# FFN slice hand-off: PSUM bank release split between the Vector and Scalar engines, and the high-part copy of the Gelu slices moved to the Scalar engine

A Trainium2 kernel in raw Bass, reviewed for correctness before it was run.

## The reference

~~~python
import numpy as np
import jax
import jax.numpy as jnp
def _softmax(x, axis=-1):
    return jax.nn.softmax(x, axis=axis)
def _gelu(x):
    return jax.nn.gelu(x, approximate=True)
def _silu(x):
    return jax.nn.silu(x)
def _sigmoid(x):
    return jax.nn.sigmoid(x)
def _layernorm(x, axis=-1, eps=1e-05):
    m = jnp.mean(x, axis=axis, keepdims=True)
    v = jnp.var(x, axis=axis, keepdims=True)
    return (x - m) / jnp.sqrt(v + eps)
def _scatter_add(tgt, idx, src, axis=0):
    return tgt.at[idx].add(src)
def _segment_sum(src, seg, n):
    return jax.ops.segment_sum(src, seg, n)
kernel_name = 'mk_hybrid_d1_jaxref_r4_762c19'
def setup_inputs(seed: int=0):
    np.random.seed(seed)
    _w = jnp.asarray
    def _L0_attn_a_setup():
        import jax, jax.numpy as jnp
        import numpy as np
        from jax import lax
        D_MODEL = 256
        D_STATE = 64
        HEADDIM = 64
        EXPAND = 2
        D_INNER = EXPAND * D_MODEL
        NHEADS = D_INNER // HEADDIM
        ROPE_FRACTION = min(0.5, HEADDIM / D_STATE)
        ROPE_DIM = int(ROPE_FRACTION * D_STATE)
        key = jax.random.key(seed)
        ks = jax.random.split(key, 8)
        B, L = (2, 512)
        d_in_proj = 2 * D_INNER + 2 * D_STATE + NHEADS
        x = jax.random.normal(ks[0], (B, L, D_MODEL), dtype=jnp.float32)
        W_in = jax.random.normal(ks[1], (D_MODEL, d_in_proj), dtype=jnp.float32) * 0.02
        W_out = jax.random.normal(ks[2], (D_INNER, D_MODEL), dtype=jnp.float32) * 0.02
        dt_bias = jax.random.normal(ks[3], (NHEADS,), dtype=jnp.float32) * 0.1
        A_log = jnp.log(jax.random.uniform(ks[4], (NHEADS,), minval=1.0, maxval=16.0, dtype=jnp.float32))
        D_skip = jnp.ones((NHEADS,), dtype=jnp.float32)
        norm_weight = jnp.ones((D_INNER,), dtype=jnp.float32)
        return {'x': x, 'W_in': W_in, 'W_out': W_out, 'dt_bias': dt_bias, 'A_log': A_log, 'D_skip': D_skip, 'norm_weight': norm_weight}
    _L0_attn_a_in = _L0_attn_a_setup()
    def _L0_attn_b_setup():
        import jax, jax.numpy as jnp
        import numpy as np
        B, L, D, H = (2, 256, 256, 8)
        HD = D // H
        def _deltanet(x, Wq, Wk, Wv, Wb, ln_w, ln_b):
            Bb, Ll, Dd = x.shape
            q = (x @ Wq).reshape(Bb, Ll, H, HD)
            k = (x @ Wk).reshape(Bb, Ll, H, HD)
            k = k / jnp.maximum(jnp.linalg.norm(k, axis=-1, keepdims=True), 1e-12)
            v = jax.nn.silu(x @ Wv).reshape(Bb, Ll, H, HD)
            beta = jax.nn.sigmoid(x @ Wb)
            qs = jnp.moveaxis(q, 1, 0)
            ks_ = jnp.moveaxis(k, 1, 0)
            vs = jnp.moveaxis(v, 1, 0)
            bs = jnp.moveaxis(beta, 1, 0)
            def step(S, inp):
                qt, kt, vt, bt = inp
                Sk = jnp.einsum('bhk,bhkv->bhv', kt, S)
                S = S + jnp.einsum('bh,bhk,bhv->bhkv', bt, kt, vt - Sk)
                ot = jnp.einsum('bhk,bhkv->bhv', qt, S)
                return (S, ot)
            S0 = jnp.zeros((Bb, H, HD, HD), x.dtype)
            _, os_ = jax.lax.scan(step, S0, (qs, ks_, vs, bs))
            o = jnp.moveaxis(os_, 0, 1).reshape(Bb, Ll, Dd)
            mu = jnp.mean(o, axis=-1, keepdims=True)
            var = jnp.var(o, axis=-1, keepdims=True)
            return (o - mu) / jnp.sqrt(var + 1e-05) * ln_w + ln_b
        key = jax.random.key(seed)
        ks = jax.random.split(key, 5)
        s = 1.0 / np.sqrt(D)
        x = jax.random.normal(ks[0], (B, L, D), jnp.float32)
        Wq = jax.random.uniform(ks[1], (D, D), jnp.float32, -s, s)
        Wk = jax.random.uniform(ks[2], (D, D), jnp.float32, -s, s)
        Wv = jax.random.uniform(ks[3], (D, D), jnp.float32, -s, s)
        Wb = jax.random.uniform(ks[4], (D, H), jnp.float32, -s, s)
        ln_w = jnp.ones((D,), jnp.float32)
        ln_b = jnp.zeros((D,), jnp.float32)
        return {'x': x, 'Wq': Wq, 'Wk': Wk, 'Wv': Wv, 'Wb': Wb, 'ln_w': ln_w, 'ln_b': ln_b}
    _L0_attn_b_in = _L0_attn_b_setup()
    def _L0_ffn_setup():
        import jax, jax.numpy as jnp
        import numpy as np
        D_IN, D_HID = (256, 1024)
        def _ternary(key, shape):
            return jax.random.randint(key, shape, -1, 2).astype(jnp.float32)
        def _tlin(x, w, s):
            return jnp.einsum('bsi,oi->bso', x, w) * s
        key = jax.random.key(seed)
        ks = jax.random.split(key, 12)
        inv = lambda fan: 1.0 / np.sqrt(fan).astype(np.float32)
        return {'x': jax.random.normal(ks[0], (4, 512, D_IN), dtype=jnp.float32), 'w1_w': _ternary(ks[1], (D_HID, D_IN)), 'w1_s': jax.random.uniform(ks[2], (D_HID,), dtype=jnp.float32) * inv(D_IN), 'w2_w': _ternary(ks[3], (D_HID, D_IN)), 'w2_s': jax.random.uniform(ks[4], (D_HID,), dtype=jnp.float32) * inv(D_IN), 'h1_w': _ternary(ks[5], (D_HID, D_HID)), 'h1_s': jax.random.uniform(ks[6], (D_HID,), dtype=jnp.float32) * inv(D_HID), 'h2_w': _ternary(ks[7], (D_HID, D_HID)), 'h2_s': jax.random.uniform(ks[8], (D_HID,), dtype=jnp.float32) * inv(D_HID), 'w3_w': _ternary(ks[9], (D_IN, D_HID)), 'w3_s': jax.random.uniform(ks[10], (D_IN,), dtype=jnp.float32) * inv(D_HID)}
    _L0_ffn_in = _L0_ffn_setup()
    _d = {'L0_attn_a_x': _L0_attn_a_in['x'], 'L0_attn_a_W_in': _L0_attn_a_in['W_in'], 'L0_attn_a_W_out': _L0_attn_a_in['W_out'], 'L0_attn_a_dt_bias': _L0_attn_a_in['dt_bias'], 'L0_attn_a_A_log': _L0_attn_a_in['A_log'], 'L0_attn_a_D_skip': _L0_attn_a_in['D_skip'], 'L0_attn_a_norm_weight': _L0_attn_a_in['norm_weight'], 'L0_attn_b_Wq': _L0_attn_b_in['Wq'], 'L0_attn_b_Wk': _L0_attn_b_in['Wk'], 'L0_attn_b_Wv': _L0_attn_b_in['Wv'], 'L0_attn_b_Wb': _L0_attn_b_in['Wb'], 'L0_attn_b_ln_w': _L0_attn_b_in['ln_w'], 'L0_attn_b_ln_b': _L0_attn_b_in['ln_b'], 'L0_ffn_w1_w': _L0_ffn_in['w1_w'], 'L0_ffn_w1_s': _L0_ffn_in['w1_s'], 'L0_ffn_w2_w': _L0_ffn_in['w2_w'], 'L0_ffn_w2_s': _L0_ffn_in['w2_s'], 'L0_ffn_h1_w': _L0_ffn_in['h1_w'], 'L0_ffn_h1_s': _L0_ffn_in['h1_s'], 'L0_ffn_h2_w': _L0_ffn_in['h2_w'], 'L0_ffn_h2_s': _L0_ffn_in['h2_s'], 'L0_ffn_w3_w': _L0_ffn_in['w3_w'], 'L0_ffn_w3_s': _L0_ffn_in['w3_s']}
    _x0 = _d['L0_attn_a_x']
    _d['L0_attn_a_x'] = jax.random.normal(jax.random.fold_in(jax.random.key(seed), 1), (8, 512, 256), dtype=_x0.dtype)
    del _x0
    return _d
def reference(L0_attn_a_x, L0_attn_a_W_in, L0_attn_a_W_out, L0_attn_a_dt_bias, L0_attn_a_A_log, L0_attn_a_D_skip, L0_attn_a_norm_weight, L0_attn_b_Wq, L0_attn_b_Wk, L0_attn_b_Wv, L0_attn_b_Wb, L0_attn_b_ln_w, L0_attn_b_ln_b, L0_ffn_w1_w, L0_ffn_w1_s, L0_ffn_w2_w, L0_ffn_w2_s, L0_ffn_h1_w, L0_ffn_h1_s, L0_ffn_h2_w, L0_ffn_h2_s, L0_ffn_w3_w, L0_ffn_w3_s):
    def _L0_attn_a_ref(x, W_in, W_out, dt_bias, A_log, D_skip, norm_weight):
        import jax, jax.numpy as jnp
        import numpy as np
        from jax import lax
        D_MODEL = 256
        D_STATE = 64
        HEADDIM = 64
        EXPAND = 2
        D_INNER = EXPAND * D_MODEL
        NHEADS = D_INNER // HEADDIM
        ROPE_FRACTION = min(0.5, HEADDIM / D_STATE)
        ROPE_DIM = int(ROPE_FRACTION * D_STATE)
        Bsz, L, _ = x.shape
        H, P, N = (NHEADS, HEADDIM, D_STATE)
        pairs = ROPE_DIM // 2
        zxbcdt = x @ W_in
        z = zxbcdt[..., :D_INNER]
        xs = zxbcdt[..., D_INNER:2 * D_INNER].reshape(Bsz, L, H, P)
        Bm = zxbcdt[..., 2 * D_INNER:2 * D_INNER + N]
        Cm = zxbcdt[..., 2 * D_INNER + N:2 * D_INNER + 2 * N]
        dt = jax.nn.softplus(zxbcdt[..., 2 * D_INNER + 2 * N:] + dt_bias)
        decay = jnp.exp(-jnp.exp(A_log) * dt)
        inv_freq = 1.0 / 10000.0 ** (jnp.arange(pairs, dtype=jnp.float32) / pairs)
        angle = dt[..., None] * inv_freq
        cos, sin = (jnp.cos(angle), jnp.sin(angle))
        def step(h, inp):
            dt_t, dec_t, B_t, C_t, x_t, cos_t, sin_t = inp
            hr = h[:, :, :ROPE_DIM, :].reshape(Bsz, H, pairs, 2, P)
            h1, h2 = (hr[..., 0, :], hr[..., 1, :])
            c, s = (cos_t[..., None], sin_t[..., None])
            rot = jnp.stack([c * h1 - s * h2, s * h1 + c * h2], axis=-2)
            h_rot = jnp.concatenate([rot.reshape(Bsz, H, ROPE_DIM, P), h[:, :, ROPE_DIM:, :]], axis=2)
            h_new = dec_t[..., None, None] * h_rot + dt_t[..., None, None] * B_t[:, None, :, None] * x_t[:, :, None, :]
            y_t = jnp.einsum('bhnp,bn->bhp', h_new, C_t)
            return (h_new, y_t)
        h0 = jnp.zeros((Bsz, H, N, P), x.dtype)
        lfirst = lambda a: jnp.moveaxis(a, 1, 0)
        inputs = (lfirst(dt), lfirst(decay), lfirst(Bm), lfirst(Cm), lfirst(xs), lfirst(cos), lfirst(sin))
        _, ys = lax.scan(step, h0, inputs)
        y = jnp.moveaxis(ys, 0, 1) + D_skip[None, None, :, None] * xs
        y = y.reshape(Bsz, L, D_INNER)
        y = y * jax.nn.silu(z)
        y = y * lax.rsqrt(jnp.mean(y * y, axis=-1, keepdims=True) + 1e-05) * norm_weight
        return y @ W_out
    def _L0_attn_b_ref(x, Wq, Wk, Wv, Wb, ln_w, ln_b):
        import jax, jax.numpy as jnp
        import numpy as np
        B, L, D, H = (2, 256, 256, 8)
        HD = D // H
        def _deltanet(x, Wq, Wk, Wv, Wb, ln_w, ln_b):
            Bb, Ll, Dd = x.shape
            q = (x @ Wq).reshape(Bb, Ll, H, HD)
            k = (x @ Wk).reshape(Bb, Ll, H, HD)
            k = k / jnp.maximum(jnp.linalg.norm(k, axis=-1, keepdims=True), 1e-12)
            v = jax.nn.silu(x @ Wv).reshape(Bb, Ll, H, HD)
            beta = jax.nn.sigmoid(x @ Wb)
            qs = jnp.moveaxis(q, 1, 0)
            ks_ = jnp.moveaxis(k, 1, 0)
            vs = jnp.moveaxis(v, 1, 0)
            bs = jnp.moveaxis(beta, 1, 0)
            def step(S, inp):
                qt, kt, vt, bt = inp
                Sk = jnp.einsum('bhk,bhkv->bhv', kt, S)
                S = S + jnp.einsum('bh,bhk,bhv->bhkv', bt, kt, vt - Sk)
                ot = jnp.einsum('bhk,bhkv->bhv', qt, S)
                return (S, ot)
            S0 = jnp.zeros((Bb, H, HD, HD), x.dtype)
            _, os_ = jax.lax.scan(step, S0, (qs, ks_, vs, bs))
            o = jnp.moveaxis(os_, 0, 1).reshape(Bb, Ll, Dd)
            mu = jnp.mean(o, axis=-1, keepdims=True)
            var = jnp.var(o, axis=-1, keepdims=True)
            return (o - mu) / jnp.sqrt(var + 1e-05) * ln_w + ln_b
        return _deltanet(x, Wq, Wk, Wv, Wb, ln_w, ln_b)
    def _L0_ffn_ref(x, w1_w, w1_s, w2_w, w2_s, h1_w, h1_s, h2_w, h2_s, w3_w, w3_s):
        import jax, jax.numpy as jnp
        import numpy as np
        D_IN, D_HID = (256, 1024)
        def _ternary(key, shape):
            return jax.random.randint(key, shape, -1, 2).astype(jnp.float32)
        def _tlin(x, w, s):
            return jnp.einsum('bsi,oi->bso', x, w) * s
        h = jax.nn.silu(_tlin(x, w1_w, w1_s)) * _tlin(x, w2_w, w2_s)
        h = jax.nn.gelu(_tlin(h, h1_w, h1_s), approximate=False)
        h = jax.nn.gelu(_tlin(h, h2_w, h2_s), approximate=False)
        return _tlin(h, w3_w, w3_s)
    x = L0_attn_a_x
    x = x + _L0_attn_a_ref(_layernorm(x, axis=-1), L0_attn_a_W_in, L0_attn_a_W_out, L0_attn_a_dt_bias, L0_attn_a_A_log, L0_attn_a_D_skip, L0_attn_a_norm_weight)
    x = x + _L0_ffn_ref(_layernorm(x, axis=-1), L0_ffn_w1_w, L0_ffn_w1_s, L0_ffn_w2_w, L0_ffn_w2_s, L0_ffn_h1_w, L0_ffn_h1_s, L0_ffn_h2_w, L0_ffn_h2_s, L0_ffn_w3_w, L0_ffn_w3_s)
    x = x + _L0_attn_b_ref(_layernorm(x, axis=-1), L0_attn_b_Wq, L0_attn_b_Wk, L0_attn_b_Wv, L0_attn_b_Wb, L0_attn_b_ln_w, L0_attn_b_ln_b)
    x = x + _L0_ffn_ref(_layernorm(x, axis=-1), L0_ffn_w1_w, L0_ffn_w1_s, L0_ffn_w2_w, L0_ffn_w2_s, L0_ffn_h1_w, L0_ffn_h1_s, L0_ffn_h2_w, L0_ffn_h2_s, L0_ffn_w3_w, L0_ffn_w3_s)
    return x
_drawn_inputs = setup_inputs
def setup_inputs(seed=0):
    import zlib
    import numpy as np
    out = dict(_drawn_inputs(seed))
    spreads = {'L0_attn_a_D_skip': (1.0, 0.2),
     'L0_attn_a_norm_weight': (1.0, 0.2),
     'L0_attn_b_ln_w': (1.0, 0.2),
     'L0_attn_b_ln_b': (0.0, 0.1)}
    factors = {}
    for name, (base, spread) in spreads.items():
        noise = np.random.default_rng([zlib.crc32(name.encode()), seed]).standard_normal(out[name].shape)
        drawn = base * np.exp(spread * noise) if base else spread * noise
        out[name] = jnp.asarray(drawn.astype(out[name].dtype))
    for name, factor in factors.items():
        out[name] = (out[name] * factor).astype(out[name].dtype)
    return out
~~~

## The kernel before

This version passed the check below.

Parts that the change does not touch are left out, as marked.

~~~python
from contextlib import ExitStack
import concourse.bass as bass
from concourse import mybir
F32 = mybir.dt.float32
F32R = mybir.dt.float32r
BF16 = mybir.dt.bfloat16
ALU = mybir.AluOpType
ACT = mybir.ActivationFunctionType
AX = mybir.AxisListType
P = 128
B, L, D = 8, 512, 256
NT = L // P
SLOTS = 3
EPS = 1e-5
H, HP, N = 8, 64, 64
DI = H * HP
PAIRS = 16
W_IN = 2 * DI + 2 * N + H
DH, HD = 8, 32
BLK = 32
NB = P // BLK
G = 2
W_QKVB = 3 * D + DH
HID = 1024
KT = HID // P
TOK = 256
UNITS = L // TOK
SLICES = KT + KT // 2 + KT // 2 + 1 + 1
HSLICES = KT + KT // 2 + KT // 2
SSM_STEPS = 8
# ... lines 31 to 33 left out
U_AHEAD, WT_AHEAD = 3, 5
# ... lines 35 to 49 left out
SSM_PLAN = spread([1, 4, 8.7, 3, 2, 3, 1, 0] * NT)
DELTA_PLAN = spread([2.8, 4, 2, 2, 1] * NT + [1] * 8 + [1] * (SUB_STEPS - 9) + [6] + [2, 1] + ([1.2, 1.2] * NB + [2]) * NT)
assert sum(SSM_PLAN) == sum(DELTA_PLAN) == UNITS * SLICES
PI = 3.141592653589793
TWO_PI_HI = 6.28125
TWO_PI_LO = 2 * PI - TWO_PI_HI
MAGIC = 1.5 * 2.0 ** 23
PI_SAFE = 3.1415925
FAR = 30000.0
# ... lines 59 to 73 left out
class Steps:
    def __init__(self, steps):
        self.steps = steps
        self.next = next(steps, None)
    def before(self, position):
        while self.next is not None and self.next < position:
            self.next = next(self.steps, None)
# ... lines 81 to 93 left out
def hybrid_kernel(nc, x_in, w_in, w_out, dt_bias, a_log, d_skip, norm_w, wqkvb, ln_w, ln_b,
                  w1, w1s, w2, w2s, h1, h1s, h2, h2s, w3, w3s, a_scr, t_scr, out):
    with ExitStack() as ctx:
        def sb(name, shape, dt=F32):
            return ctx.enter_context(nc.sbuf_tensor(name, shape, dt))
        def sem(name):
            return ctx.enter_context(nc.semaphore(name))
# ... lines 101 to 153 left out
        with ExitStack() as ssm:
            def sa(name, shape, dt=F32):
                return ssm.enter_context(nc.sbuf_tensor(name, shape, dt))
# ... lines 157 to 193 left out
        with ExitStack() as dl:
            def sd(name, shape, dt=F32):
                return dl.enter_context(nc.sbuf_tensor(name, shape, dt))
# ... lines 197 to 209 left out
            with ExitStack() as d1:
                def s1_(name, shape):
                    return d1.enter_context(nc.sbuf_tensor(name, shape, F32))
# ... lines 213 to 221 left out
            with ExitStack() as d2:
                def s2_(name, shape):
                    return d2.enter_context(nc.sbuf_tensor(name, shape, F32))
                au = s2_("au", [P, BLK, BLK])
                prod = s2_("prod", [P, BLK * BLK])
            with ExitStack() as d3:
                def s3_(name, shape):
                    return d3.enter_context(nc.sbuf_tensor(name, shape, F32))
# ... lines 230 to 237 left out
        F = [ctx.enter_context(nc.psum_tensor(f"F{i}", [P, 512], F32)) for i in range(4)]
        Q = [ctx.enter_context(nc.psum_tensor(f"Q{i}", [P, 512], F32)) for i in range(4)]
# ... lines 240 to 250 left out
        a_stats, a_rstd = Signal(sem("a_stats"), 1), Signal(sem("a_rstd"), 1)
        d_stats, d_rstd = Signal(sem("d_stats"), UNITS), Signal(sem("d_rstd"), UNITS)
        f_stats, f_rstd = Signal(sem("f_stats"), UNITS), Signal(sem("f_rstd"), UNITS)
        a_xn = Signal(sem("a_xn"), NT)
        a_xTp = Signal(sem("a_xTp"), NT)
# ... lines 256 to 269 left out
        a_hat = Signal(sem("a_hat"), NT)
        a_hatT = Signal(sem("a_hatT"), NT)
        a_bT = Signal(sem("a_bT"), NT)
        a_cT = Signal(sem("a_cT"), NT)
        a_score = Signal(sem("a_score"), NT)
        a_pm = Signal(sem("a_pm"), NT)
        a_wx = Signal(sem("a_wx"), NT)
        a_y = Signal(sem("a_y"), NT)
        a_yv = Signal(sem("a_yv"), NT)
        a_ysq = Signal(sem("a_ysq"), NT)
        a_yr = Signal(sem("a_yr"), NT)
        a_yTp = Signal(sem("a_yTp"), NT)
        a_yT = Signal(sem("a_yT"), NT)
        a_out = Signal(sem("a_out"), NT)
        a_res = Signal(sem("a_res"), NT)
        a_clear = Signal(sem("a_clear"), 1)
        f_xn = Signal(sem("f_xn"), UNITS)
        f_ps = Signal(sem("f_ps"), UNITS * SLICES, 1)
        f_free = Signal(sem("f_free"), UNITS * SLICES, 4 + 1)
        f_xhi = Signal(sem("f_xhi"), UNITS)
        f_xlo = Signal(sem("f_xlo"), UNITS)
        f_act = Signal(sem("f_act"), UNITS * HSLICES)
        f_hi = Signal(sem("f_hi"), UNITS * HSLICES)
        f_lo = Signal(sem("f_lo"), UNITS * HSLICES, 2)
        d_clear = Signal(sem("d_clear"), 2)
        d_xn = Signal(sem("d_xn"), NT)
        d_xTp = Signal(sem("d_xTp"), NT)
        d_xT = Signal(sem("d_xT"), NT)
        d_proj = Signal(sem("d_proj"), NT)
        d_q = Signal(sem("d_q"), NT)
        d_qkv = Signal(sem("d_qkv"), NT)
        d_ss = Signal(sem("d_ss"), NT)
        d_rn = Signal(sem("d_rn"), NT)
        d_kn = Signal(sem("d_kn"), NT)
        d_beta = Signal(sem("d_beta"), NT)
        d_bm = Signal(sem("d_bm"), NT)
        d_kqT = Signal(sem("d_kqT"), NT)
        d_kqc = Signal(sem("d_kqc"), NT)
        d_padA = Signal(sem("d_padA"), NT)
        d_padV = Signal(sem("d_padV"), NT)
        d_pad2A = Signal(sem("d_pad2A"), NT)
# ... lines 311 to 338 left out
        def uw_step(t):
            return D20 + D2_STEPS * (t - 1) + U_AHEAD if t else D20 - 2
        def wt_step(t):
            return D20 + D2_STEPS * (t - 1) + WT_AHEAD if t else D20 - 1
        block = ctx.enter_context(nc.Block())
        def ffn_dst(j):
            if j < KT:
                return hA_hi[:, j:j + 1, :], hA_lo[:, j:j + 1, :], 1
# ... lines 347 to 350 left out
            return hA_hi[:, k:k + 2, :], hA_lo[:, k:k + 2, :], 2
        XT_SLICE, W3_SLICE = HSLICES, HSLICES + 1
        def bank_of(s):
            return F[(s + 1) % 4]
        @block.sync
        def _(sp):
# ... lines 357 to 365 left out
            def x_dram(ap, b):
                return ap[:, b] if isinstance(b, int) else ap[:, bass.ds(b, 1)].squeeze(1)
            def x_slot(b):
                return x_sb[:, b % SLOTS] if isinstance(b, int) else x_sb[:, bass.ds(sp.snap(b % SLOTS), 1)].squeeze(1)
            def load(b):
                sp.dma_start(x_slot(b), x_dram(x_v, b)).then_inc(x_loaded.handle, 16)
# ... lines 372 to 390 left out
                                     t_load[t, c]).then_inc(d_tbd.handle, 16)
            sp.wait_ge(x_loaded.handle, 16)
            load(1)
            with sp.Fori(1, B - 1) as b:
                sp.wait_ge(x_loaded.handle, x_loaded.at(b, 16))
                sp.wait_ge(x_stored.handle, x_stored.at(b - 2, 16))
                load(b + 1)
                delta(b - 1)
                store(b - 1)
            delta(B - 2)
            delta(B - 1)
            store(B - 2)
            store(B - 1)
            sp.wait_ge(x_stored.handle, x_stored.credit + 16 * B)
        @block.gpsimd
        def _(pool):
            own = Own(pool, pool_own)
            pool.sem_inc(x_stored.handle, x_stored.credit)
            pool.sem_inc(f_free.handle, 4)
            pool.sem_inc(f_lo.handle, f_lo.credit)
            def select(out_, in_, pattern, op, fill, mult, base=0):
                own(pool.affine_select(out=out_, in_=in_, pattern=pattern, compare_op=op, fill=fill,
                                       base=base, channel_multiplier=mult))
            own(pool.memset(ones[:], 1.0))
            own(pool.memset(far_i[:], FAR))
            own(pool.memset(past[:], 1.0))
            own(pool.memset(half_pi[:], PI / 2))
            own(pool.memset(neg_half[:], -0.5))
            own(pool.memset(bdmask[:], 1.0))
            for i in range(PAIRS):
                own(pool.memset(freq[:, i:i + 1], float(1.0 / 10000.0 ** (i / PAIRS))))
            select(ident[:], ones[:], [[-1, P]], ALU.is_equal, 0.0, 1)
            select(far_i[:], far_i[:], [[-1, P]], ALU.is_equal, 0.0, 1)
            select(tri[:], ones[:], [[1, P]], ALU.is_ge, 0.0, -1)
            select(stri[:], ones[:], [[-1, P]], ALU.is_gt, 0.0, 1)
            select(past[:], past[:], [[0, 4], [-1, P]], ALU.is_gt, 0.0, 1)
            for c in range(NB):
# ... lines 428 to 430 left out
                select(bdmask[s], bdmask[s], [[1, 4]], ALU.is_equal, 0.0, 0, base=-c)
            pool.sem_inc(const_done, 1)
            pool.wait_ge(w_dma, 16 * 13)
            for dst, src in ((w1_sb, w1), (w2_sb, w2), (h1_sb, h1), (h2_sb, h2), (w3_sb, w3)):
                pool.dma_start(dst[:], src.rearrange("(k p) o -> p k o", p=P)).then_inc(wr_dma, 16)
            def rsqrt(ready, value, dst, var, src, done):
                pool.wait_ge(ready.handle, value)
                pool.sem_inc(pool_gate, 1)
                own(pool.tensor_scalar(var, src, EPS, None, ALU.add))
                pool.tensor_tensor(dst, var, neg_half[:, 0:dst.shape[1]], ALU.pow).then_inc(done.handle, 1)
            def rsqrt_delta(p_seq, u):
                s = slice(2 * u, 2 * u + 2)
                rsqrt(d_stats, d_stats.at(p_seq, u + 1), drstd[:, s], dve2[:, s], dmv2[:, s, 1], d_rstd)
            def rsqrt_ssm(b):
                rsqrt(a_stats, a_stats.at(b, 1), rstd[:], ve[:], mv[:, :, 1], a_rstd)
            def rsqrt_ffn(p, u):
                s = slice(2 * u, 2 * u + 2)
                rsqrt(f_stats, f_stats.at(p, u + 1), frstd[:, s], fve[:, s], fmv[:, s, 1], f_rstd)
            def ffn(p, b, final):
                for u in range(UNITS):
                    for j in range(HSLICES):
                        yield u * SLICES + j + 0.5
                        n = u * HSLICES + j
                        pool.wait_ge(f_hi.handle, f_hi.at(p, n + 1))
                        hi, lo, w = ffn_dst(j)
                        pool.tensor_tensor(lo, hid[:, n % 2, 0:w, :], hi.bitcast(F32),
                                           ALU.subtract).then_inc(f_lo.handle, 1)
                    yield u * SLICES + W3_SLICE + 0.5
                    if not final:
                        rsqrt_delta(b, u)
            def ssm_stage(b, p):
                yield 0
                own(pool.memset(cT[:], 0.0))
                own(pool.memset(hst[:], 0.0))
                own(pool.memset(phase[:], 0.0))
                pool.sem_inc(a_clear.handle, 1)
                for t in range(NT):
                    yield SSM_STEPS * t + 2
                    pool.wait_ge(a_zx.handle, a_zx.at(b, t + 1))
                    pool.wait_ge(a_sumc.handle, a_sumc.at(b, t + 1))
                    pool.tensor_tensor(xdt[:], xs[:], bcast(dta[:, 0, :], 2, HP), ALU.mult)
                    pool.tensor_tensor(xD[:], xs[:], bcast(d_row[:], 2, HP), ALU.mult)
# ... lines 473 to 476 left out
                    pool.wait_ge(a_ysq.handle, a_ysq.at(b, t + 1))
                    pool.sem_inc(pool_gate, 1)
                    own(pool.tensor_scalar(yve[:], yss[:], 1.0 / DI, EPS, ALU.mult, ALU.add))
                    pool.tensor_tensor(yrstd[:], yve[:], neg_half[:, 0:1], ALU.pow).then_inc(a_yr.handle, 1)
# ... lines 481 to 483 left out
            def delta_stage(b, p, next_ssm=True):
# ... lines 485 to 487 left out
                own(pool.affine_select(out=ti[:], in_=ti[:], pattern=[[1, BLK], [-1, BLK]],
                                       compare_op=ALU.not_equal, fill=1.0, base=0, channel_multiplier=0))
                pool.sem_inc(d_clear.handle, 1)
                for t in range(NT):
                    yield D1_STEPS * t + 1
# ... lines 493 to 498 left out
                pool.wait_ge(d_inv.handle, d_inv.at(b, 1))
                pool.sem_inc(pool_gate, 1)
                own(pool.memset(tbd[:], 0.0))
                own(pool.memset(sbd[:], 0.0))
                own(pool.memset(pbd[:], 0.0))
                pool.sem_inc(d_clear.handle, 1)
                for t in range(NT):
                    yield D20 + D2_STEPS * t
                    if t:
                        pool.wait_ge(d_o.handle, d_o.at(b, t))
                        pool.sem_inc(pool_gate, 1)
                    own(pool.memset(pool_pad[:], 0.0))
                    for c in range(NB):
                        s = slice(BLK * c, BLK * (c + 1))
                        own(pool.tensor_copy(pbd[s, :, s], pc[s, t]))
                    pool.sem_inc(d_pbd.handle, 1)
                    if t == 2:
                        rsqrt_ffn(p, 0)
# ... lines 517 to 535 left out
        def _(act):
# ... lines 537 to 541 left out
            def xt_high(p, s):
                act.wait_ge(f_ps.handle, f_ps.at(p, s + 1))
                act.copy(xf_hi[:].rearrange("p t k n -> p (t k n)"), bank_of(s)[:]).then_inc(f_xhi.handle, 1)
            def ffn(p, b, more=True):
                for u in range(UNITS):
                    s0 = u * SLICES
                    for j in range(HSLICES):
                        n = u * HSLICES + j
                        s = s0 + j
                        yield s + 0.5
                        act.wait_ge(f_ps.handle, f_ps.at(p, s + 1))
                        act.wait_ge(f_lo.handle, f_lo.at(p, n - 1))
                        ps = bank_of(s)
                        if j < KT:
                            act.activation(gate[:, n % 2, :], ps[:, 0:TOK], ACT.Silu,
                                           scale=s1_sb[:, j:j + 1]).then_inc(f_act.handle, 1)
                            continue
                        scales, k = (sh1_sb, 2 * (j - KT)) if j < KT + KT // 2 else (sh2_sb, 2 * (j - KT - KT // 2))
                        act.activation(hid[:, n % 2, 0, :], ps[:, 0:TOK], ACT.Gelu, scale=scales[:, k:k + 1])
                        act.activation(hid[:, n % 2, 1, :], ps[:, TOK:2 * TOK], ACT.Gelu,
                                       scale=scales[:, k + 1:k + 2]).then_inc(f_act.handle, 1)
                    yield s0 + XT_SLICE + 0.5
                    if u + 1 < UNITS or more:
                        xt_high(p, s0 + XT_SLICE)
            def ssm_stage(b, p):
                for t in range(NT):
                    yield SSM_STEPS * t
                    act.wait_ge(a_xTp.handle, a_xTp.at(b, t + 1))
                    act.copy(xT[:].rearrange("p k n -> p (k n)"), Q[0][:, 0:D]).then_inc(a_xT.handle, 1)
                    yield SSM_STEPS * t + 1
                    nc.scalar.preload_act_table_set("natural_log_exp_and_others")
                    act.wait_ge(a_dtv.handle, a_dtv.at(b, t + 1))
                    own(act.activation(dtab[:], dtv[:], ACT.Abs))
                    own(act.activation(dte[:], dtab[:], ACT.Exp, scale=-1.0))
                    act.activation(dtl[:], dte[:], ACT.Ln, bias=1.0).then_inc(a_soft.handle, 1)
                    act.copy(bc[:].rearrange("p k n -> p (k n)"), Q[3][:, 0:2 * N])
                    act.copy(xs[:].rearrange("p k n -> p (k n)"), Q[2][:])
                    own(act.activation(sz[:], Q[1][:], ACT.Silu))
                    act.sem_inc(a_zx.handle, 1)
                    act.copy(hat[:, :, :, 2 * PAIRS:N], bcast(bc[:, :, 2 * PAIRS:N], 2, H)).then_inc(a_flat.handle, 1)
                    yield SSM_STEPS * t + 2
                    act.wait_ge(a_ang.handle, a_ang.at(b, t + 1))
                    own(act.activation(anga[:], angr[:], ACT.Abs))
                    act.activation(sinT[:], angr[:], ACT.Sin)
                    act.activation(cosT[:], anga[:], ACT.Sin, scale=-1.0, bias=half_pi[:]).then_inc(a_trig.handle, 1)
                    nc.scalar.preload_act_table_set("natural_log_exp_and_others")
                    act.activation(decays[:].rearrange("p k h -> p (k h)"), sums[:, 16:40], ACT.Exp,
                                   scale=-1.0).then_inc(a_dec.handle, 1)
                    act.wait_ge(a_segp.handle, a_segp.at(b, t + 1))
                    act.activation(seg[:, 0:4, :].rearrange("p h t -> p (h t)"), Q[1][:], ACT.Exp, scale=-1.0)
                    act.activation(seg[:, 4:8, :].rearrange("p h t -> p (h t)"), Q[2][:], ACT.Exp,
                                   scale=-1.0).then_inc(a_exp.handle, 1)
                    yield SSM_STEPS * t + 3
                    act.wait_ge(a_hatT.handle, a_hatT.at(b, t + 1))
                    act.copy(bT[:].rearrange("p k n -> p (k n)"), Q[3][:]).then_inc(a_bT.handle, 1)
                    yield SSM_STEPS * t + 5
                    act.wait_ge(a_yv.handle, a_yv.at(b, t + 1))
# ... lines 599 to 602 left out
                    act.wait_ge(a_yTp.handle, a_yTp.at(b, t + 1))
                    act.copy(yT[:].rearrange("p k n -> p (k n)"), Q[3][:]).then_inc(a_yT.handle, 1)
            def pads(g, t):
                for h in range(2):
                    s = slice(HD * h, HD * (h + 1))
                    act.copy(kqpad[s, 0, h, :], kT[s, g])
                    last = act.copy(kqpad[s, 1, h, :], qT[s, t, g])
                return last
            def delta_stage(b, p, next_ssm=True):
                for t in range(NT):
                    yield D1_STEPS * t
                    act.wait_ge(d_xTp.handle, d_xTp.at(b, t + 1))
                    act.copy(xTd[:].rearrange("p k n -> p (k n)"), Q[0][:, 0:D]).then_inc(d_xT.handle, 1)
                    yield D1_STEPS * t + 1
                    act.wait_ge(d_proj.handle, d_proj.at(b, t + 1))
                    act.activation(ksq[:].rearrange("p h d -> p (h d)"), Q[1][:, D:2 * D], ACT.Square)
                    act.copy(k_sb[:].rearrange("p h d -> p (h d)"), Q[1][:, D:2 * D])
                    act.activation(sig[:], Q[2][:, 0:D + DH], ACT.Tanh, scale=0.5).then_inc(d_qkv.handle, 1)
                    if t:
                        act.wait_ge(d_ast.handle, d_ast.at(b, t * NB * 16))
                    act.copy(q_sb[:], Q[1][:, 0:D]).then_inc(d_q.handle, 1)
                    yield D1_STEPS * t + 2
                    act.wait_ge(d_kqT.handle, d_kqT.at(b, t + 1))
                    act.copy(qT[:, t].rearrange("p g n -> p (g n)"), Q[3][:, 0:D])
                    own(act.copy(kT[:].rearrange("p g n -> p (g n)"), Q[3][:, D:2 * D]))
                    act.sem_inc(d_kqc.handle, 1)
                    pads(0, t).then_inc(d_padA.handle, 1)
                    yield D1_STEPS * t + 3
                    act.wait_ge(d_gram.handle, d_gram.at(b, 2 * t + 1))
                    pads(1, t).then_inc(d_pad2A.handle, 1)
                for t in range(NT):
                    yield uw_step(t)
                    act.wait_ge(d_uwp.handle, d_uwp.at(b, t + 1))
                    uwp = Q[1][:].rearrange("p (h k d) -> p k h d", h=DH, k=2)
                    act.copy(w_sb[:], uwp[:, 1])
                    act.copy(u_sb[t % 2], uwp[:, 0]).then_inc(d_uwc.handle, 1)
                    yield wt_step(t)
                    act.wait_ge(d_wTp.handle, d_wTp.at(b, t + 1))
                    act.copy(wT[t % 2].rearrange("p g n -> p (g n)"), Q[1][:, 0:D]).then_inc(d_wT.handle, 1)
            own.restart()
            alone(ssm_stage(0, 0))
# ... lines 644 to 654 left out
        def _(dve):
            own = Own(dve, dve_own)
            dve.wait_ge(w_dma, 16 * 13)
            for k in range(4):
                last = dve.tensor_scalar(wout_sb[:, k, :], wout_sb[:, k, :], nw_sb[:, k:k + 1], None, ALU.mult)
            last.then_inc(wout_done, 1)
            dve.wait_ge(const_done, 1)
            dve.wait_ge(arow_done, 1)
            def x_slot(b):
                if isinstance(b, int):
                    return x_sb[:, b % SLOTS]
                return x_sb[:, bass.ds(dve.snap(b % SLOTS), 1)].squeeze(1)
            def ssm_stats(b):
# ... lines 668 to 674 left out
                last.then_inc(a_stats.handle, 1)
            def unit_stats(x, t, means, done):
                for i in range(2):
                    last = dve.bn_stats(fbst[:, i, :], x[:, t + i, :])
                own(last)
                for i in range(2):
                    last = dve.bn_aggr(means[:, t + i, :], fbst[:, i, :])
                last.then_inc(done.handle, 1)
            def normed(dst, x, t, mean, dev):
                return dve.tensor_scalar(dst, x[:, t, :], mean[:, t, 0:1], dev[:, t:t + 1],
                                         ALU.subtract, ALU.mult)
            def norm_unit(p, x, u):
                dve.wait_ge(f_rstd.handle, f_rstd.at(p, u + 1))
                normed(xnf[:, 0, :], x, 2 * u, fmv, frstd)
                normed(xnf[:, 1, :], x, 2 * u + 1, fmv, frstd).then_inc(f_xn.handle, 1)
            def xt_low(p, s, p_to, u):
                dve.wait_ge(f_xhi.handle, f_xhi.at(p_to, u + 1))
                dve.tensor_tensor(xf_lo[:].rearrange("p t k n -> p (t k n)"), bank_of(s)[:],
                                  xf_hi[:].rearrange("p t k n -> p (t k n)").bitcast(F32),
                                  ALU.subtract).then_inc(f_xlo.handle, 1)
                dve.wait_ge(f_xlo.handle, f_xlo.at(p_to, u + 1))
                dve.sem_inc(f_free.handle, 1)
            def ffn(p, b, final, b_next=None):
                x = x_slot(b)
                for u in range(UNITS):
                    s0 = u * SLICES
                    for j in range(HSLICES):
                        n = u * HSLICES + j
                        s = s0 + j
                        yield s + 0.5
                        dve.wait_ge(f_act.handle, f_act.at(p, n + 1))
                        hi, lo, w = ffn_dst(j)
                        if j < KT:
                            dve.wait_ge(f_lo.handle, f_lo.at(p, n - 1))
                            own(dve.scalar_tensor_tensor(hid[:, n % 2, 0, :], bank_of(s)[:, TOK:2 * TOK],
                                                         s2_sb[:, j:j + 1], gate[:, n % 2, :],
                                                         ALU.mult, ALU.mult))
                        dve.sem_inc(f_free.handle, 1)
                        dve.tensor_copy(hi, hid[:, n % 2, 0:w, :]).then_inc(f_hi.handle, 1)
                        if j == HSLICES - 2:
                            if u + 1 < UNITS:
                                norm_unit(p, x, u + 1)
                            elif b_next is not None:
                                norm_unit(p + 1, x_slot(b_next), 0)
                    s = s0 + XT_SLICE
                    yield s + 0.5
                    if u + 1 < UNITS:
                        xt_low(p, s, p, u + 1)
                    elif b_next is not None:
                        xt_low(p, s, p + 1, 0)
                    else:
                        dve.sem_inc(f_free.handle, 1)
                    s = s0 + W3_SLICE
                    yield s + 0.5
                    dve.wait_ge(f_ps.handle, f_ps.at(p, s + 1))
                    o = bank_of(s)[:].rearrange("p (t d) -> p t d", t=2)
                    own(dve.tensor_tensor(hid[:, 0], o, bcast(w3s_row[:], 1, 2), ALU.mult))
                    dve.sem_inc(f_free.handle, 1)
                    xu = x[:, 2 * u:2 * u + 2, :]
                    own(dve.tensor_tensor(xu, xu, hid[:, 0], ALU.add))
                    if not final:
                        unit_stats(x, 2 * u, dmv2, d_stats)
                if final:
                    dve.sem_inc(x_final.handle, 1)
            def ssm_stage(b, p):
                yield 0
                x = x_slot(b)
                for t in range(NT):
                    yield SSM_STEPS * t
                    if t == 0:
                        dve.wait_ge(a_rstd.handle, a_rstd.at(b, 1))
                        normed(xn[:], x, t, mv, rstd).then_inc(a_xn.handle, 1)
                        dve.wait_ge(a_clear.handle, a_clear.at(b, 1))
                    yield SSM_STEPS * t + 1
                    dve.wait_ge(a_proj.handle, a_proj.at(b, t + 1))
                    dve.tensor_tensor(dtv[:], Q[3][:, 2 * N:2 * N + H], bias_row[:], ALU.add).then_inc(a_dtv.handle, 1)
# ... lines 751 to 757 left out
                    own(dve.tensor_copy(sums[:], Q[0][:, 0:40]))
                    dve.sem_inc(a_sumc.handle, 1)
                    own(dve.tensor_tensor(ang[:], bcast(sums[:, 0:16].rearrange("p (k h) -> p k h", k=2), 3, PAIRS),
                                          freq[:].unsqueeze(1).unsqueeze(1).broadcast_to([P, 2, H, PAIRS]), ALU.mult))
                    own(dve.tensor_tensor(ang[:], ang[:], bcast(phase[:], 1, 2), ALU.add))
                    own(dve.tensor_scalar(angk[:], ang[:], 1.0 / (2 * PI), MAGIC, ALU.mult, ALU.add))
                    own(dve.tensor_scalar(angk[:], angk[:], MAGIC, None, ALU.subtract))
                    own(dve.scalar_tensor_tensor(ang[:], angk[:], -TWO_PI_HI, ang[:], ALU.mult, ALU.add))
                    own(dve.scalar_tensor_tensor(ang[:], angk[:], -TWO_PI_LO, ang[:], ALU.mult, ALU.add))
# ... lines 767 to 809 left out
                    own(dve.scalar_tensor_tensor(x[:, t, :], Q[2][:, 0:D], yrstd[:], x[:, t, :],
                                                 ALU.mult, ALU.add))
                    dve.sem_inc(a_res.handle, 1)
                    if t % 2:
                        unit_stats(x, t - 1, fmv, f_stats)
# ... lines 815 to 820 left out
            def delta_stage(b, p, next_ssm=True):
                yield 0
                x = x_slot(b)
                for t in range(NT):
                    yield D1_STEPS * t
                    if t == 0:
                        dve.wait_ge(d_rstd.handle, d_rstd.at(b, UNITS))
                        normed(xnd[:], x, t, dmv2, drstd).then_inc(d_xn.handle, 1)
                        dve.wait_ge(d_clear.handle, d_clear.at(b, 1))
                    yield D1_STEPS * t + 1
                    dve.wait_ge(d_qkv.handle, d_qkv.at(b, t + 1))
                    own(dve.tensor_reduce(srow[:], ksq[:], AX.X, ALU.add))
                    dve.tensor_scalar(srow[:], srow[:], 1e-24, None, ALU.max).then_inc(d_ss.handle, 1)
                    own(dve.tensor_scalar(sig[:], sig[:], 0.5, 0.5, ALU.mult, ALU.add))
                    dve.sem_inc(d_beta.handle, 1)
# ... lines 836 to 857 left out
                    own(dve.tensor_tensor(pc[:, t].rearrange("p (g h) i -> p g h i", g=G), gram[:, 1],
                                          umask[:].unsqueeze(1).unsqueeze(1).broadcast_to([P, G, 4, BLK]), ALU.mult))
                    dve.sem_inc(d_pc.handle, 1)
                for i in range(1, BLK):
                    yield SUB0 + (i - 1) // 2
# ... lines 863 to 866 left out
                    own(dve.tensor_reduce(ti[:, 0:i, i], pr, AX.X, ALU.add, negate=True))
                dve.sem_inc(d_inv.handle, 1)
                def normed_o(t):
                    dve.wait_ge(d_ors.handle, d_ors.at(b, t + 1))
                    own(dve.tensor_scalar(on[:], Q[2][:, 0:D], dmv[:, 0:1], drs[:], ALU.subtract, ALU.mult))
                    dve.sem_inc(d_done.handle, 1)
                    own(dve.tensor_tensor(on[:], on[:], lnw_row[:], ALU.mult))
                    own(dve.tensor_tensor(on[:], on[:], lnb_row[:], ALU.add))
# ... lines 875 to 909 left out
            ssm_stats(1)
            norm_unit(0, x_slot(0), 0)
            xt_low(0, -1, 0, 0)
            window(ssm_stage(1, 1), ffn(0, 0, False, 1), SSM_PLAN)
            with dve.Fori(1, B - 1) as b:
                own.restart()
                window(delta_stage(b - 1, 2 * b), ffn(2 * b - 1, b, False, b - 1), DELTA_PLAN)
                window(ssm_stage(b + 1, 2 * b + 1), ffn(2 * b, b - 1, True, b + 1), SSM_PLAN)
            own.restart()
            window(delta_stage(B - 2, 2 * B - 2, False), ffn(2 * B - 3, B - 1, False, B - 2), DELTA_PLAN)
            window(delta_stage(B - 1, 2 * B - 1, False), ffn(2 * B - 2, B - 2, True, B - 1), DELTA_PLAN)
            alone(ffn(2 * B - 1, B - 1, True))
        @block.tensor
        def _(pe):
            pe.wait_ge(w_dma, 16 * 13)
            pe.wait_ge(const_done, 1)
            pe.wait_ge(wout_done, 1)
            def bank(p, s):
                pe.wait_ge(f_free.handle, f_free.at(p, s - 3))
                return bank_of(s)
            def xt(p, s, p_to, u):
                pe.wait_ge(f_xn.handle, f_xn.at(p_to, u + 1))
                ps = bank(p, s)
                for t in range(2):
                    for k in range(2):
                        o = (2 * t + k) * P
                        last = pe.transpose(ps[:, o:o + P], xnf[:, t, k * P:(k + 1) * P], ident[:])
                last.then_inc(f_ps.handle, 1)
            def ffn(p, b, more=True):
                for u in range(UNITS):
                    s0 = u * SLICES
                    n0 = u * HSLICES
                    for j in range(KT):
                        yield s0 + j
                        if j == 0:
                            pe.wait_ge(f_xlo.handle, f_xlo.at(p, u + 1))
                        ps = bank(p, s0 + j)
                        for i, w in enumerate((w1_sb, w2_sb)):
                            for k in range(2):
                                for part in (xf_hi, xf_lo):
                                    last = pe.matmul(ps[:, i * TOK:(i + 1) * TOK].rearrange("p (t n) -> p t n", t=2),
                                                     w[:, k, j * P:(j + 1) * P], part[:, :, k, :],
                                                     start=(k == 0 and part is xf_hi), stop=(k == 1 and part is xf_lo))
                        last.then_inc(f_ps.handle, 1)
                    for layer, (w, src) in enumerate(((h1_sb, (hA_hi, hA_lo)), (h2_sb, (hB_hi, hB_lo)))):
                        for j in range(KT // 2):
                            s = s0 + KT + layer * (KT // 2) + j
                            yield s
                            ps = bank(p, s)
                            for ks in (range(KT - 2), range(KT - 2, KT)):
                                for i in range(2):
                                    o = (2 * j + i) * P
                                    for k in ks:
                                        if j == 0 and i == 0:
                                            done = k + 1 if layer == 0 else KT + k // 2 + 1
                                            pe.wait_ge(f_lo.handle, f_lo.at(p, n0 + done))
                                        for part in src:
                                            last = pe.matmul(ps[:, i * TOK:(i + 1) * TOK], w[:, k, o:o + P],
                                                             part[:, k, :], start=(i == 0 and k == 0 and part is src[0]),
                                                             stop=(i == 1 and k == KT - 1 and part is src[1]),
                                                             skip_group_check=True)
                                    if ks.start == 0 and i == 0:
                                        yield s + 0.5
                            last.then_inc(f_ps.handle, 1)
                    yield s0 + XT_SLICE
                    if u + 1 < UNITS:
                        xt(p, s0 + XT_SLICE, p, u + 1)
                    elif more:
                        xt(p, s0 + XT_SLICE, p + 1, 0)
                    yield s0 + W3_SLICE
                    ps = bank(p, s0 + W3_SLICE)
                    for t in range(2):
                        if t:
                            yield s0 + W3_SLICE + 0.5
                        for k in range(KT):
                            if t == 0:
                                pe.wait_ge(f_lo.handle, f_lo.at(p, n0 + KT + KT // 2 + k // 2 + 1))
                            for part in (hA_hi, hA_lo):
                                last = pe.matmul(ps[:, t * D:(t + 1) * D], part[:, k, t * P:(t + 1) * P], w3_sb[:, k, :],
                                                 start=(k == 0 and part is hA_hi), stop=(k == KT - 1 and part is hA_lo))
                    last.then_inc(f_ps.handle, 1 if u + 1 < UNITS or more else 2)
            def ssm_stage(b, p):
                for t in range(NT):
# ... lines 993 to 1173 left out
def kernel(**inputs):
# ... lines 1175 to 1205 left out
    args = [nc.dram_tensor(f"{k}_dram", v.shape, F32, kind="ExternalInput").ap() for k, v in arrays.items()]
    a_scr = nc.dram_tensor("a_scr", (NT, NB, DH, BLK, BLK), F32, kind="Internal").ap()
    t_scr = nc.dram_tensor("t_scr", (NT, NB, DH, BLK, BLK), F32, kind="Internal").ap()
    out = nc.dram_tensor("out_dram", (B * L, D), F32, kind="ExternalOutput").ap()
# ... lines 1210 to 1213 left out
~~~

## The change

The Gelu slices of the FFN need nothing from VectorE except a rounding copy and a bank release, so both move to ScalarE, which already produces the values. The single release counter `f_free` becomes `f_freeV` (gate, transpose and W3 slices, from VectorE) and `f_freeA` (Gelu slices, from ScalarE). `bank()` on TensorE works out which slice last held the bank and waits on the matching counter. `f_act`, `f_hi` and the new `f_hiA` then count only the slices of their own kind, which takes VectorE out of the second half of each unit.

~~~diff
--- before.py
+++ after.py
@@ -284,13 +284,15 @@
         a_res = Signal(sem("a_res"), NT)
         a_clear = Signal(sem("a_clear"), 1)
         f_xn = Signal(sem("f_xn"), UNITS)
         f_ps = Signal(sem("f_ps"), UNITS * SLICES, 1)
-        f_free = Signal(sem("f_free"), UNITS * SLICES, 4 + 1)
+        f_freeV = Signal(sem("f_freeV"), UNITS * (KT + 2), 1)
+        f_freeA = Signal(sem("f_freeA"), UNITS * KT)
         f_xhi = Signal(sem("f_xhi"), UNITS)
         f_xlo = Signal(sem("f_xlo"), UNITS)
-        f_act = Signal(sem("f_act"), UNITS * HSLICES)
-        f_hi = Signal(sem("f_hi"), UNITS * HSLICES)
+        f_act = Signal(sem("f_act"), UNITS * KT)
+        f_hi = Signal(sem("f_hi"), UNITS * KT)
+        f_hiA = Signal(sem("f_hiA"), UNITS * KT)
         f_lo = Signal(sem("f_lo"), UNITS * HSLICES, 2)
         d_clear = Signal(sem("d_clear"), 2)
         d_xn = Signal(sem("d_xn"), NT)
         d_xTp = Signal(sem("d_xTp"), NT)
@@ -405,9 +407,8 @@
         @block.gpsimd
         def _(pool):
             own = Own(pool, pool_own)
             pool.sem_inc(x_stored.handle, x_stored.credit)
-            pool.sem_inc(f_free.handle, 4)
             pool.sem_inc(f_lo.handle, f_lo.credit)
             def select(out_, in_, pattern, op, fill, mult, base=0):
                 own(pool.affine_select(out=out_, in_=in_, pattern=pattern, compare_op=op, fill=fill,
                                        base=base, channel_multiplier=mult))
@@ -450,9 +451,12 @@
                 for u in range(UNITS):
                     for j in range(HSLICES):
                         yield u * SLICES + j + 0.5
                         n = u * HSLICES + j
-                        pool.wait_ge(f_hi.handle, f_hi.at(p, n + 1))
+                        if j < KT:
+                            pool.wait_ge(f_hi.handle, f_hi.at(p, u * KT + j + 1))
+                        else:
+                            pool.wait_ge(f_hiA.handle, f_hiA.at(p, u * KT + j - KT + 1))
                         hi, lo, w = ffn_dst(j)
                         pool.tensor_tensor(lo, hid[:, n % 2, 0:w, :], hi.bitcast(F32),
                                            ALU.subtract).then_inc(f_lo.handle, 1)
                     yield u * SLICES + W3_SLICE + 0.5
@@ -557,10 +561,12 @@
                                            scale=s1_sb[:, j:j + 1]).then_inc(f_act.handle, 1)
                             continue
                         scales, k = (sh1_sb, 2 * (j - KT)) if j < KT + KT // 2 else (sh2_sb, 2 * (j - KT - KT // 2))
                         act.activation(hid[:, n % 2, 0, :], ps[:, 0:TOK], ACT.Gelu, scale=scales[:, k:k + 1])
-                        act.activation(hid[:, n % 2, 1, :], ps[:, TOK:2 * TOK], ACT.Gelu,
-                                       scale=scales[:, k + 1:k + 2]).then_inc(f_act.handle, 1)
+                        own(act.activation(hid[:, n % 2, 1, :], ps[:, TOK:2 * TOK], ACT.Gelu,
+                                           scale=scales[:, k + 1:k + 2]))
+                        act.sem_inc(f_freeA.handle, 1)
+                        act.copy(ffn_dst(j)[0], hid[:, n % 2]).then_inc(f_hiA.handle, 1)
                     yield s0 + XT_SLICE + 0.5
                     if u + 1 < UNITS or more:
                         xt_high(p, s0 + XT_SLICE)
             def ssm_stage(b, p):
@@ -692,26 +698,25 @@
                 dve.tensor_tensor(xf_lo[:].rearrange("p t k n -> p (t k n)"), bank_of(s)[:],
                                   xf_hi[:].rearrange("p t k n -> p (t k n)").bitcast(F32),
                                   ALU.subtract).then_inc(f_xlo.handle, 1)
                 dve.wait_ge(f_xlo.handle, f_xlo.at(p_to, u + 1))
-                dve.sem_inc(f_free.handle, 1)
+                dve.sem_inc(f_freeV.handle, 1)
             def ffn(p, b, final, b_next=None):
                 x = x_slot(b)
                 for u in range(UNITS):
                     s0 = u * SLICES
                     for j in range(HSLICES):
                         n = u * HSLICES + j
                         s = s0 + j
                         yield s + 0.5
-                        dve.wait_ge(f_act.handle, f_act.at(p, n + 1))
-                        hi, lo, w = ffn_dst(j)
                         if j < KT:
+                            dve.wait_ge(f_act.handle, f_act.at(p, u * KT + j + 1))
                             dve.wait_ge(f_lo.handle, f_lo.at(p, n - 1))
                             own(dve.scalar_tensor_tensor(hid[:, n % 2, 0, :], bank_of(s)[:, TOK:2 * TOK],
                                                          s2_sb[:, j:j + 1], gate[:, n % 2, :],
                                                          ALU.mult, ALU.mult))
-                        dve.sem_inc(f_free.handle, 1)
-                        dve.tensor_copy(hi, hid[:, n % 2, 0:w, :]).then_inc(f_hi.handle, 1)
+                            dve.sem_inc(f_freeV.handle, 1)
+                            dve.tensor_copy(ffn_dst(j)[0], hid[:, n % 2, 0:1, :]).then_inc(f_hi.handle, 1)
                         if j == HSLICES - 2:
                             if u + 1 < UNITS:
                                 norm_unit(p, x, u + 1)
                             elif b_next is not None:
@@ -722,15 +727,15 @@
                         xt_low(p, s, p, u + 1)
                     elif b_next is not None:
                         xt_low(p, s, p + 1, 0)
                     else:
-                        dve.sem_inc(f_free.handle, 1)
+                        dve.sem_inc(f_freeV.handle, 1)
                     s = s0 + W3_SLICE
                     yield s + 0.5
                     dve.wait_ge(f_ps.handle, f_ps.at(p, s + 1))
                     o = bank_of(s)[:].rearrange("p (t d) -> p t d", t=2)
                     own(dve.tensor_tensor(hid[:, 0], o, bcast(w3s_row[:], 1, 2), ALU.mult))
-                    dve.sem_inc(f_free.handle, 1)
+                    dve.sem_inc(f_freeV.handle, 1)
                     xu = x[:, 2 * u:2 * u + 2, :]
                     own(dve.tensor_tensor(xu, xu, hid[:, 0], ALU.add))
                     if not final:
                         unit_stats(x, 2 * u, dmv2, d_stats)
@@ -924,9 +929,20 @@
             pe.wait_ge(w_dma, 16 * 13)
             pe.wait_ge(const_done, 1)
             pe.wait_ge(wout_done, 1)
             def bank(p, s):
-                pe.wait_ge(f_free.handle, f_free.at(p, s - 3))
+                before = s - 4
+                if before >= -1 or not isinstance(p, int) or p:
+                    if before < -1:
+                        before, p = before + UNITS * SLICES, p - 1
+                    u, j = divmod(before, SLICES) if before >= 0 else (0, None)
+                    if j is None:
+                        pe.wait_ge(f_freeV.handle, f_freeV.at(p, 0))
+                    elif KT <= j < HSLICES:
+                        pe.wait_ge(f_freeA.handle, f_freeA.at(p, u * KT + j - KT + 1))
+                    else:
+                        done = j + 1 if j < KT else KT + 1 + j - XT_SLICE
+                        pe.wait_ge(f_freeV.handle, f_freeV.at(p, u * (KT + 2) + done))
                 return bank_of(s)
             def xt(p, s, p_to, u):
                 pe.wait_ge(f_xn.handle, f_xn.at(p_to, u + 1))
                 ps = bank(p, s)
~~~

## The check

The check is the build for the chip, then a run in the instruction-level simulator with its race detector on. The run must end, and the outputs must be finite and agree with the reference within bounds. The ways it can end:

A. it passes
B. a data race: two accesses to the same memory (SBUF, PSUM or DRAM) that nothing orders, a PSUM bank conflict among them
C. a semaphore race: a wait that different increments can meet, or an increment or clear that is not ordered with a wait and can change what the wait sees
D. deadlock or hang: instructions wait on each other for ever, whether the build finds the cycle, the simulator stops, or the run times out
E. NaN or inf turns up in an output or on the way
F. wrong values: finite, but they differ from the reference by more than the check allows
G. a read of memory that was never written or still holds another tile's data, or an access out of bounds
H. the build refuses the kernel: no space, an operand or instruction that the hardware rules do not allow, or a check of the builder such as low-precision accumulation
I. the chip stops the program with an error

## The review, before the run

**PSUM bank release (highest risk).** A bank returns after four slices, so slice s must wait for s-4. One unit has 18 slices: gate 0–7, Gelu 8–15, transpose 16, W3 17. VectorE adds 8+1+1 = 10 to `f_freeV` per unit, 20 per pass, matching `UNITS * (KT + 2)`. Its credit of 1 is the opening `xt_low(0, -1, 0, 0)`. ScalarE adds 8 to `f_freeA` per unit, 16 per pass.

`bank()` with numbers:
- p=0, s=-1..2: `before` is below -1 and p is integer 0, so there is no wait; these are first uses of F[0]..F[3].
- p=0, s=3: `before`=-1 waits `f_freeV` ≥ 1, the opening transpose in F[0].
- s=4: j=0, `f_freeV.at(p, 1)`. s=12: j=8, `f_freeA.at(p, 1)`. s=17: j=13, `f_freeA` 6.
- s=20: j=16 gives done=9. s=21: j=17 gives done=10. s=22: u=1, j=0 gives 11.
- p≥1, s=0,1: slices 32 and 33 of p-1, `f_freeA` 15 and 16. s=2: slice 34, `f_freeV` 19. s=3: `f_freeV.at(p, 0)`, all 20 of pass p-1.

A symbolic p short-circuits before any truth test. Each of the two counters has one incrementing engine, which raises it only with `sem_inc`, so no wait can be met by another increment.

**Release on ScalarE.** The second Gelu is wrapped in `own(...)` before `act.sem_inc(f_freeA.handle, 1)`. Covering an earlier instruction by owning the last one is already done at `own(act.activation(sz[:], ...))`. The following `act.copy` therefore reads both finished halves of `hid`.

**`hid`.** ScalarE waits `f_lo.at(p, n - 1)`, so Pool has finished n-2. Pool waited `f_hi` or `f_hiA` first, so the copy of n-2 is finished too. W3 writes `hid[:, 0]` after `f_ps`, which follows TensorE's wait for all 16 `f_lo` of the unit. ScalarE's next write there, at j=8, follows `f_lo` for j=6, which VectorE reaches only after W3.

**`hA_hi`, `hB_hi` and the low parts.** ScalarE overwrites them after `f_ps` of that slice, when earlier TensorE reads are over. TensorE reads them after `f_lo`, which follows `f_hiA`.

**Counts.** `f_act`, `f_hi` and `f_hiA` each get 16 per pass. Their waits use `u * KT + j + 1` or `u * KT + j - KT + 1`. `f_lo` stays at 32.

**Lost transitive ordering.** VectorE no longer waits on ScalarE for j≥8.
- `norm_unit` at j=14 rewrites `xnf`. VectorE's `f_act` wait at j=7 implies `f_ps` for s0+7, after the transpose at s0-2, so the old `xnf` has been read.
- `xt_low` still waits `f_xhi`.
- Pool no longer waits on VectorE for j≥8. In the final-FFN window it has no `rsqrt_delta`, and the delta stage then clears memory shared with the SSM tensors. It must still wait `f_stats` of the last SSM tile to produce `f_rstd`, and VectorE posts that after its last residual add.

**Deadlock.** Instruction order on each engine is unchanged apart from the ScalarE copy. Every new cross-engine wait was already implied by the old chain, so no cycle appears.

**Last pass.** The bare `f_freeV` increment at the absent transpose meets no wait; TensorE's last `f_freeV` wait there is for j=7 of unit 1. W3 waits `f_freeA` for j=13.

**Shapes and numerics.** `hid[:, n % 2]` and the destination are both [128, 2, 256]. `xt_high` already has ScalarE write the same kind of high part. Pool still subtracts the stored high part, so any rounding difference goes into the low part. The Trainium skill's ScalarE activation page lists copy in every table set.

Least trusted: ordering inside the delta stage that the old FFN waits may have supplied by accident, since parts of that stage are not shown.

A 87%, B 6%, C 1%, D 2%, E 0.5%, F 1.5%, G 0.5%, H 1%, I 0.5%.
Forecast: A.

## The result

The version passed the check.

## Why

The one run above passed; the reasons below are read from the code. The counts take `at(p, n)` as credit, plus p full passes, plus n, as its uses imply.

**Bank release.** TensorE reuses a bank every four slices, so slice s must wait for the reader of slice s-4. `bank()` gets that index from `before = s - 4`, then picks the counter by slice kind. A unit has 18 slices: VectorE releases 8 gate slices, the transpose and W3, and ScalarE releases 8 Gelu slices. Per pass that is 20 and 16, the sizes in `UNITS * (KT + 2)` and `UNITS * KT`.

At the seams:
- s=12 follows slice 8 and waits `f_freeA` 1.
- s=21 follows W3 and waits `f_freeV` 10.
- s=0 of a later pass wraps to slice 32 and waits `f_freeA` 15 of pass p-1.
- s=3 waits `f_freeV.at(p, 0)`: the opening transpose in pass 0, and all 20 of the previous pass later.

Had `done` been one lower for W3, TensorE could write the bank while VectorE still read it (not run).

**Early release on ScalarE.** `own(act.activation(hid[:, n % 2, 1, :], ...))` stands before `act.sem_inc(f_freeA.handle, 1)`. The bank is therefore given back only when the second Gelu has finished reading, and the copy to `ffn_dst(j)[0]` reads finished values. Without `own`, the bare increment could fire, and the copy could read `hid`, before that activation has completed (not run).

**Counters that changed size.** `f_act` and `f_hi` lost their second-half increments, so their size fell to `UNITS * KT` and their waits became `u * KT + j + 1`. Had the size stayed at 32, a wait in pass 1 would ask for 16 increments that never come (not run). `f_lo` keeps 32 because Pool still makes a low part for each of the 16 gate and Gelu slices of a unit.

**`hid` in two slots.** The writers wait `f_lo.at(p, n - 1)`, which means Pool has finished slice n-2. Pool first waits `f_hi` or `f_hiA` for that slice, so the high copy is finished too. W3 writes `hid[:, 0]` after `f_ps`, and TensorE waited for all 16 low parts of the unit before that.

**High parts.** A Gelu slice in the second layer rewrites `hA_hi` after `f_ps` of that slice. TensorE issued all its reads of the old `hA_hi` earlier, and matmuls complete in order. TensorE reads the new high part after `f_lo`, which follows `f_hiA`.

**Waits VectorE gave up.** `norm_unit` still rewrites `xnf` safely. The earlier `xt_low` on VectorE waited `f_xhi`, which ScalarE posts after the `f_ps` of the transpose that read `xnf`.

**Not settled.** The run does not separate these reasons from one another, and no run with a part left out is given. Whether the delta stage once leaned on the old FFN waits cannot be read in full from the printed parts; the pass shows that the run met no fault there. Any gain in speed is not shown.

## On a chip

The Trainium skill's PSUM page says that two engines on one bank and quadrant at once raise an error on the chip and can return wrong data; the code orders every hand-over of an FFN bank by a semaphore, but no chip run is shown. How ScalarE rounds the high part on silicon, compared with VectorE, is also not shown; Pool subtracts the stored high part, so by the code a small difference would move into the low part.

## The review in hindsight

The review forecast the pass. What decided it was working `bank()` through at its seams: the first uses, s=3 in pass 0, the Gelu boundary, and the wrap into the previous pass. Those are the places where an index split over two counters would most easily be off by one.

The second good step was the section on lost ordering. It asked what VectorE and Pool no longer learn once VectorE stops waiting for ScalarE on slices 8 to 15, instead of checking only the new waits.

For `xnf` it took a longer road than needed. It went through the `f_act` wait at j=7, while VectorE's own earlier `xt_low`, with its wait on `f_xhi`, already orders the rewrite.

The statement that every new cross-engine wait was implied by the old chain was asserted in one line. It holds as far as deadlock goes: for a Gelu slice the old `f_free` and `f_hi` increments already came after ScalarE's Gelu by way of `f_act`, and ScalarE's new copy adds no wait on another engine. A line saying so would have closed it.

## What to carry to other kernels

When one release counter is split by producer, list which engine releases each slice, recount the increments per pass, and test the wait formula at the first uses, at each change of producer and at the wrap into the previous pass. When an engine drops out of a chain, look for orderings that its old waits gave to buffers elsewhere. A bare semaphore increment that is meant to signal an engine instruction needs that instruction's completion first; the Trainium skill's PSUM page says that an increment on a trailing nop, a sequencer instruction, is not a completion signal.
